# A change to a kernel

A Trainium2 kernel in raw Bass. Each change is traced through the code before it is run; then its result is given, and at the end why.

## The inputs

From the reference program:

~~~python
kernel_name = 'mk_conv_attn_hybrid_d2_conv_nhwc256_r4_900e4d'
~~~

The reference program's inputs, by name, type and shape:

~~~text
x: float32 [16, 56, 56, 64]
L0_conv_gamma: float32 [1, 1, 1, 64]
L0_conv_beta: float32 [1, 1, 1, 64]
L1_attn_gamma: float32 [64]
L1_attn_beta: float32 [64]
L1_ffn_router_w: float32 [8, 64]
L1_ffn_w1: float32 [8, 64, 64]
L1_ffn_b1: float32 [8, 64]
L1_ffn_w2: float32 [8, 64, 64]
L1_ffn_b2: float32 [8, 64]
~~~

## The kernel

This version passes the check below. Parts that the changes do not touch are left out, as marked.

~~~python
import concourse.bass as bass
from concourse import mybir
from contextlib import ExitStack
H = 2
BLK = 64
NB = 7
CH = NB * BLK
TAIL = (NB - 1) * BLK
MOVES = 2 * H
C = 64
# ... lines 11 to 16 stand in the diff
ITERS = 5
EPS_W = 1e-5
EPS_LN = 1e-5
SLOT2 = [0, 1, 0, 1, 0, 1, 2]
SLOT3 = [0, 1, 2, 0, 1, 2, 3]
NX = 4
ROUTE_GEXP = 3
OUTSIDE = 16384.0
def hybrid_kernel(nc, x, g0, b0, g1, b1v, rw, w1, b1, w2, b2, k_eye, k_fold, k_group, k_block, k_band,
                  k_rank, k_sel, out):
    f32, bf16, f32r = mybir.dt.float32, mybir.dt.bfloat16, mybir.dt.float32r
    ALU, ACT, AX = mybir.AluOpType, mybir.ActivationFunctionType, mybir.AxisListType
    IMGS, HH, WW, _ = x.shape
    NP = IMGS // H
    TOK = HH * WW
    CPI = TOK // CH
    G = NP * CPI
    N = IMGS * TOK
    PTOK = H * TOK // 128
# ... lines 36 to 45 left out
    with ctx:
        def sb(name, shape, dt=f32):
            return ctx.enter_context(nc.sbuf_tensor(name, shape, dt))
        def pb(name, shape):
            return ctx.enter_context(nc.psum_tensor(name, shape, f32))
# ... lines 51 to 57 stand in the diff
        selector = sb("selector", [128, H * 4 * 128], bf16)
        outside = sb("outside", [KEYS, 4 * H * BLK], bf16)
# ... lines 60 to 66 stand in the diff
        w1_lo = sb("w1_lo", [128, E * C], f32r)
# ... lines 68 to 74 stand in the diff
        logits = sb("logits", [128, NB * CPI, E])
        def carve(at, shape, dt=f32, rows=128, base=arena, size=ARENA):
            n = 1
            for d in shape:
                n *= d
            cols = n if dt != bf16 else (n + 1) // 2
            assert at[0] + cols <= size, (at, n)
            view = base[0:rows, at[0]:at[0] + cols]
            at[0] += cols
            if dt != f32:
                view = view.bitcast(dt)
            if len(shape) == 2:
                view = view.rearrange("p (a b) -> p a b", a=shape[0])
            if len(shape) == 3:
                view = view.rearrange("p (a b c) -> p a b c", a=shape[0], b=shape[1])
            return view
        x1 = carve([0], [NX, PTOK * C], base=resid, size=G * CH)
        at = [4 * CH]
        colsum = carve(at, [NP, C])
        colsum2 = carve(at, [2, C])
        gram = carve(at, [C])
        srow = carve(at, [C])
        scol = carve(at, [1])
        outer = carve(at, [C])
        psig = carve(at, [2, C])
        pq = carve(at, [2, C])
        p15 = carve(at, [C])
        covd = carve(at, [C])
        small1 = carve(at, [16])
# ... lines 104 to 111 stand in the diff
        block = carve(at, [64])
        gam0 = carve(at, [C], rows=64)
        at = [0]
        x2 = carve(at, [4, CH])
        keys_t = carve(at, [7, CH + 2 * WIN])
        qry = carve(at, [3, NB, H * BLK])
        at = [ARENA - 3 * NB * CPI * E]
        pick = carve(at, [3, NB * CPI * E]).rearrange("p k (t e) -> p k t e", e=E)
        at3 = [0]
        tn_in = carve(at3, [2, H * CH], rows=64)
        hid = carve(at3, [2, H * CH])
        gated = carve(at3, [2, H * CH])
# ... lines 124 to 145 stand in the diff
        p2 = pb("p2", [128, 512])
        p34 = pb("p34", [128, 2, 512])
        p56 = pb("p56", [128, 2, 512])
        p7 = pb("p7", [128, 512])
        s_const, s_weights, s_x1 = sem("consts_in"), sem("weights_in"), [sem(f"x1_in{i}") for i in range(NX)]
        s_x1p = {n: [sem(f"x1_piece_in{n}_{i}") for i in range(3)] for n in (0, NP - 1)}
        s_zero, s_prep, s_prep_pool = sem("zeroed"), sem("prep_done"), sem("prep_pool")
        s_gram, s_colsum = sem("gram_done"), sem("colsum_done")
        s_cd, s_cp, s_ca = sem("chain_dve"), sem("chain_pe"), sem("chain_act")
        s_x2 = [sem(f"x2_in{i}") for i in range(7)]
        s_xt, s_xts, s_y, s_ys, s_yb = sem("xt"), sem("xt_copied"), sem("y"), sem("y_copied"), sem("yb")
        s_v, s_w, s_ln, s_r, s_n = sem("norm_steps"), sem("norm_var"), sem("norm_log"), sem("norm_rsqrt"), sem("norm_newton")
# ... lines 158 to 165 stand in the diff
        s_ti = [sem(f"tn_in{i}") for i in range(2)]
        s_hi, s_lo, s_cs, s_cpt = sem("tn_hi"), sem("tn_lo"), sem("comb_steps"), sem("comb_parts")
        s_ct, s_cts, s_ctd = sem("comb_t"), sem("comb_t_copied"), sem("comb_t_doubled")
        s_h, s_g, s_c, s_gm = sem("hidden"), sem("gelu"), sem("weights_spread"), sem("gated")
        s_l2, s_y3s, s_tt, s_fin = sem("second_layer"), sem("expert_sum_copied"), sem("back_t"), sem("fin")
        s_out = [sem(f"stored{i}") for i in range(2)]
        def wait(eng, s, n):
            if not isinstance(n, int) or n > 0:
                eng.wait_ge(s, n)
        def walk(eng, step, period, chunks, skew, after=lambda c: None):
# ... lines 176 to 189 left out
        def prv(c, d):
            return (c - d) % CPI
        def norms(has):
            lo = 0 if has(0) else 1 if has(3) else 2
            hi = 3 if has(4) else 2 if has(3) else 1
            return lo, hi
        def route_image(g, c):
            im = g // 7 - (1 if c == 6 else 2)
            return im if 0 <= im < NP - 1 and c != 5 else None
        blk = ctx.enter_context(nc.Block())
        @blk.sync
        def _(sp):
            def load(n):
                pieces = PIECES if n in s_x1p else [(0, PTOK * C)]
                for k, (lo, hi) in enumerate(pieces):
                    sp.dma_start(x1[:, n % NX, lo:hi], x_pairs[n][:, lo:hi])\
                      .then_inc(s_x1[n % NX] if k == len(pieces) - 1 else s_x1p[n][k], 16)
            for n in range(NX):
# ... lines 208 to 219 stand in the diff
                load(n)
            def step(g, c, has):
                if has(0):
                    wait(sp, s_xt, g - 2)
                    for tile, tokens in pieces(x_tokens, g, x2[:, SLOT3[c], :]):
                        sp.dma_start(tile, tokens).then_inc(s_x2[c], 16)
            walk(sp, step, 7, G, 0)
            sp.wait_ge(s_xt, G)
            def step3(g, c, has):
                if has(0):
                    wait(sp, s_hi, g - 1)
                    wait(sp, s_lo, g - 1)
                    sp.dma_start(tn_in[:, c, :].rearrange("p (h n) -> p h n", h=H),
                                 spill[g].rearrange("(h p) n -> p h n", h=H)).then_inc(s_ti[c], 16)
                if has(2):
                    wait(sp, s_fin, g - 1)
                    for tile, tokens in pieces(out_tokens, g - 2, fin[:, c, :]):
                        sp.dma_start(tokens, tile).then_inc(s_out[c], 16)
            for c in range(2):
                sp.wait_ge(s_sp[c], 16)
                step3(c, c, lambda d: d == 0)
            for k in range(3):
                spilled = sum(1 for c in range(7) if SLOT2[c] == k) * NP
                sp.wait_ge(s_sp[k], 16 * spilled)
            sp.wait_ge(s_s, G)
# ... lines 245 to 249 left out
            for c in range(2):
                sp.wait_ge(s_out[c], 16 * MOVES * (G // 2))
        @blk.gpsimd
        def _(pool):
            v = nc.gpsimd
            for dst, src in ((w1_f[0:64, :].rearrange("d (e f) -> d e f", e=E), w1.rearrange("e d f -> d e f")),
                             (w1_f[64:128, :].rearrange("d (e f) -> d e f", e=E), w1.rearrange("e d f -> d e f")),
                             (w2_s[:, :, :], w2.rearrange("(j e) f d -> (e f) j d", e=2)),
                             (b1_s[:, :], b1.rearrange("(j e) f -> (e f) j", e=2))):
# ... lines 259 to 264 stand in the diff
            v.memset(white[:, :, :], 0.0)
            v.memset(ones, 1.0)
            v.memset(v_s[:, :, :, :], 1.0).then_inc(s_zero, 1)
            pool.wait_ge(s_zero, 1)
            for h in range(H):
                pool.dma_start(router[64 * h:64 * h + 64, h, :], rw.rearrange("e c -> c e"),
# ... lines 271 to 291 stand in the diff
                v.tensor_copy(b2_p[r:r + 64, k, :], bias_p[r:r + 64, p, 0:H * C]).then_inc(s_prep_pool, 1)
                n += 1
                pool.wait_ge(s_prep_pool, n)
# ... lines 295 to 301 stand in the diff
            v.memset(qry, 0.0)
            v.memset(keys_t[:, 0, 0:WIN], 0.0)
            v.memset(keys_t[:, 6, WIN + CH:], 0.0).then_inc(s_zero, 1)
            def step(g, c, has):
# ... lines 306 to 312 stand in the diff
                    sl = SLOT2[cq]
                    wait(pool, s_t, q + 1)
# ... lines 315 to 321 stand in the diff
                    wait(pool, s_tn, q + 1)
                    v.tensor_tensor(resid[:, bass.ds(q * CH, CH)], t_s[:, sl].rearrange("p b c -> p (b c)"),
                                    tn_s[:, sl].rearrange("p b c -> p (b c)"), ALU.add).then_inc(s_res, 1)
            def after(c):
                if c == 2:
                    pool.wait_ge(s_s, G)
                    v.memset(ct_s, 0.0)
                    v.memset(cparts, 0.0).then_inc(s_zero, 1)
            walk(pool, step, 7, G, 5, after)
        @blk.scalar
# ... lines 332 to 338 stand in the diff
            act.wait_ge(s_ca, 2)
            a.activation(small1[0:64, 4:5], small1[0:64, 3:4], ACT.Exp, scale=-0.5).then_inc(s_ca, 1)
            act.wait_ge(s_cd, 4)
            def step(g, c, has):
                if has(0):
                    wait(act, s_xt, g + 1)
                    wait(act, s_y, g)
                    a.activation(xt_s[:, :], p01[:, 0, 0:CH], ACT.Identity, bias=neg_mean[:, :]).then_inc(s_xts, 1)
                if has(6):
                    q, cq = g - 6, prv(c, 6)
                    wait(act, s_l, q + 1)
                    if cq == 0:
                        before = q // 7 - 1 if isinstance(q, int) else cur["period"] - 1
                        if not isinstance(before, int) or before >= 0:
                            wait(act, s_top, before * 17 + 1)
                    a.activation(logits[:, cq * NB:(cq + 1) * NB, :], p2[:, CH:CH + NB * E].rearrange("p (b e) -> p b e", b=NB),
# ... lines 355 to 362 stand in the diff
                    wait(act, s_s, q - 1)
                    if isinstance(q, int) and q == 0:
                        act.wait_ge(s_zero, 2)
                    if cq < 6:
                        a.activation(keys_t[:, cq + 1, 0:WIN], p2[:, CH - WIN:CH], ACT.Copy)
                    if cq > 0:
                        a.activation(keys_t[:, cq - 1, WIN + CH:], p2[:, 0:WIN], ACT.Copy)
                    a.activation(keys_t[:, cq, WIN:WIN + CH], p2[:, 0:CH], ACT.Copy).then_inc(s_kts, 1)
                    for h in range(H):
                        r = slice(64 * h, 64 * h + 64)
                        last = a.activation(qry[r, SLOT2[cq], :, 64 * h:64 * h + 64], p2[r, 0:CH].rearrange("p (b q) -> p b q", b=NB), ACT.Copy)
                    last.then_inc(s_xnts, 1)
                if has(3):
# ... lines 376 to 382 stand in the diff
                    wait(act, s_vt, q + 1)
                    wait(act, s_o, q)
                    a.activation(v_s[:, :, :, 0:C].rearrange("p b h c -> p (b h) c"),
                                 p56[0:KEYS].rearrange("p a (n c) -> p (a n) c", c=C)[:, 0:NB * H, :], ACT.Copy).then_inc(s_vs, 1)
                if has(5):
                    q, sl = g - 5, SLOT2[prv(c, 5)]
                    wait(act, s_tnt, q + 1)
                    wait(act, s_l, q - 1)
                    if not isinstance(q, int) or q >= 2:
                        uses = sum(1 for k in range(prv(c, 5)) if SLOT2[k] == sl)
                        per = sum(1 for k in range(7) if SLOT2[k] == sl)
                        image = q // 7 if isinstance(q, int) else cur["i"](prv(c, 5))
                        wait(act, s_sp[sl], 16 * (image * per + uses))
                    a.activation(tnt_s[:, sl, :], p01[:, 0, 0:CH], ACT.Copy).then_inc(s_tnts, 1)
                    wait(act, s_tnts, q + 1)
                    act.dma_start(spill[q], tnt_s[:, sl, :]).then_inc(s_sp[sl], 16)
                im = image_routed(g, c)
                if c == ROUTE_GEXP and im is not None:
                    wait(act, s_gap, im + 1)
                    a.activation(top[:, 3, :], top[:, 2, :], ACT.Exp).then_inc(s_gexp, 1)
                lo, hi = norms(has)
                if lo < hi:
                    wait(act, s_w, g + 1)
                    a.activation(sm[:, 6, lo:hi, :], sm[:, 4, lo:hi, :], ACT.Ln, scale=1.0 / C).then_inc(s_ln, 1)
                    wait(act, s_ln, g + 1)
                    a.activation(sm[:, 7, lo:hi, :], sm[:, 6, lo:hi, :], ACT.Exp, scale=-0.5).then_inc(s_r, 1)
# ... lines 409 to 429 left out
            def double(g, c):
                wait(act, s_cts, g + 1)
                wait(act, s_l2, 4 * (g - 1))
                a.activation(ct_s[H * CP:, c, :], ct_s[0:H * CP, c, :], ACT.Copy).then_inc(s_ctd, 1)
            def high(g, c, n):
                wait(act, s_ti[c], 16 * n)
                wait(act, s_h, 4 * (g - 1))
                a.activation(thl[0:64, c], tn_in[:, c].rearrange("p (h n) -> p h n", h=H), ACT.Copy).then_inc(s_hi, 1)
            def step3(g, c, has, i, first=0):
# ... lines 439 to 441 left out
                if has(1):
                    wait(act, s_l2, 4 * g)
                    wait(act, s_tt, g - 1)
                    a.activation(y3, p2[:, 0:CH], ACT.Copy).then_inc(s_y3s, 1)
# ... lines 446 to 452 left out
            for c in range(7):
                step(G + c, c, lambda d, c=c: d > c)
                if c == 3:
                    act.wait_ge(s_t2, G)
                    high(0, 0, 1)
                    a.preload_act_table_set("gelu_and_others")
                if c == 4:
                    act.wait_ge(s_zero, 3)
# ... lines 461 to 476 left out
        def _(dve):
            v = nc.vector
            n_cd = [0]
            def link(ins):
                n_cd[0] += 1
                ins.then_inc(s_cd, 1)
                dve.wait_ge(s_cd, n_cd[0])
            for n in range(NP):
                if n in s_x1p:
                    for k in range(3):
                        dve.wait_ge(s_x1p[n][k], 16)
                dve.wait_ge(s_x1[n % NX], 16 * (n // NX + 1))
                v.tensor_reduce(colsum[:, n, :], x1[:, n % NX, :].rearrange("p (t c) -> p c t", c=C), AX.X, ALU.add).then_inc(s_colsum, 1)
            dve.wait_ge(s_colsum, NP)
# ... lines 491 to 496 stand in the diff
            v.tensor_copy(gram[0:64], p34[0:64, 0, 0:C])
            link(v.tensor_copy(gram[64:128], p34[64:128, 0, C:2 * C]))
            dve.wait_ge(s_cp, 1)
            v.tensor_copy(scol, p2[:, C:C + 1])
            link(v.tensor_copy(srow, p2[:, 0:C]))
            v.tensor_scalar(neg_mean[:, :], scol, -1.0 / N, None, ALU.mult)
            link(v.tensor_scalar(outer, srow, scol, -1.0 / N, ALU.mult, ALU.mult))
            link(v.tensor_tensor(outer, outer, p2[:, 2 * C:3 * C], ALU.add))
            link(v.tensor_tensor(outer, outer, block, ALU.mult))
# ... lines 506 to 514 left out
            for it in range(ITERS - 1):
                dve.wait_ge(s_cp, 3 + 2 * it)
                v.tensor_scalar(p15[0:64], psig[0:64, 0, :], 1.5, None, ALU.mult)
                link(v.tensor_copy(pq[0:64].rearrange("p a b -> p (a b)"), p2[0:64, 0:2 * C]))
                dve.wait_ge(s_cp, 4 + 2 * it)
                link(v.scalar_tensor_tensor(psig[0:64, 0, :], p7[0:64, 0:C], -0.5, p15[0:64], ALU.mult, ALU.add))
            dve.wait_ge(s_ca, 3)
            link(v.tensor_tensor(small1[0:64, 5:6], small1[0:64, 0:1], small1[0:64, 4:5], ALU.mult))
            link(v.scalar_tensor_tensor(small1[0:64, 6:7], small1[0:64, 5:6], -0.5, small1[0:64, 4:5], ALU.mult, ALU.mult))
            link(v.scalar_tensor_tensor(small1[0:64, 7:8], small1[0:64, 6:7], 1.5, small1[0:64, 4:5], ALU.add, ALU.mult))
            link(v.tensor_scalar(rmat[0:64], psig[0:64, 0, :], small1[0:64, 7:8], None, ALU.mult))
# ... lines 526 to 534 stand in the diff
                    wait(dve, s_gexp, im + 1)
                else:
                    wait(dve, s_top, im * 17 + (k + 1 if k < 12 else k))
                val = pick[:, 2]
                r = 0 if k < 6 else 1
                def over_e(x):
                    return x.unsqueeze(2).to_broadcast([128, T, E])
                if k in (0, 6):
                    ins = v.tensor_reduce(top[:, r, :], val, AX.X, ALU.max)
                if k in (1, 7):
                    ins = v.tensor_tensor(pick[:, r], val, over_e(top[:, r, :]), ALU.is_equal)
                if k in (2, 8):
                    ins = v.tensor_tensor(pick[:, r], pick[:, r], rank[:, :].unsqueeze(1).to_broadcast([128, T, E]), ALU.mult)
                if k in (3, 9):
                    ins = v.tensor_reduce(top[:, 4, :], pick[:, r], AX.X, ALU.max)
                if k in (4, 10):
                    ins = v.tensor_tensor(pick[:, r], pick[:, r], over_e(top[:, 4, :]), ALU.is_equal)
                if k == 5:
                    ins = v.scalar_tensor_tensor(val, pick[:, 0], -1e30, val, ALU.mult, ALU.add)
                if k == 11:
                    v.tensor_tensor(top[:, 2, :], top[:, 1, :], top[:, 0, :], ALU.subtract).then_inc(s_gap, 1)
                    return
                if k == 12:
                    ins = v.tensor_scalar(top[:, 0, :], top[:, 3, :], 1.0, None, ALU.add)
                if k == 13:
                    ins = v.reciprocal(top[:, 1, :], top[:, 0, :])
                if k == 14:
                    ins = v.tensor_tensor(top[:, 2, :], top[:, 3, :], top[:, 1, :], ALU.mult)
                if k == 15:
                    ins = v.tensor_tensor(pick[:, 0], pick[:, 0], over_e(top[:, 1, :]), ALU.mult)
# ... lines 565 to 605 stand in the diff
                routed = None if im is None or c == 5 else 3 * ((c + 1) % 7)
                if routed is not None:
                    route(im, routed)
                    route(im, routed + 1)
                if has(6) and prv(c, 6) == 6:
                    wait(dve, s_ls, g - 5)
                    v.tensor_copy(pick[:, 2], logits[:, :, :]).then_inc(s_top, 1)
                if lo < hi:
                    wait(dve, s_r, g + 1)
                    v.tensor_tensor(sm[:, 8, lo:hi, :], sm[:, 4, lo:hi, :], sm[:, 7, lo:hi, :], ALU.mult).then_inc(s_n, 1)
                    wait(dve, s_n, g * 3 + 1)
                    v.scalar_tensor_tensor(sm[:, 8, lo:hi, :], sm[:, 8, lo:hi, :], -0.5 / C, sm[:, 7, lo:hi, :], ALU.mult, ALU.mult).then_inc(s_n, 1)
                    wait(dve, s_n, g * 3 + 2)
                    v.scalar_tensor_tensor(sm[:, 9, lo:hi, :], sm[:, 8, lo:hi, :], 1.5, sm[:, 7, lo:hi, :], ALU.add, ALU.mult).then_inc(s_n, 1)
# ... lines 620 to 628 stand in the diff
                    for b in range(NB):
                        last = v.scalar_tensor_tensor(t_s[:, sl3, b, :], o_s[:, b, 0:C], sm[:, 9, 1, b:b + 1], gam1[:, :],
                                                      ALU.mult, ALU.mult)
                    last.then_inc(s_t, 1)
                if routed is not None:
                    route(im, routed + 2)
# ... lines 635 to 643 stand in the diff
                step(g, g % 7, lambda d, g=g: d <= g)
            with dve.Fori(2, G // 7) as i:
                cur["period"] = i
                for c in range(7):
                    step(i * 7 + c, c, lambda d: True)
            def ct_copy(g, c):
                wait(dve, s_ct, g + 1)
                v.tensor_copy(ct_s[0:H * CP, c, :], p7[0:H * CP, 0:CH]).then_inc(s_cts, 1)
            def low(g, c):
                wait(dve, s_hi, g + 1)
# ... lines 654 to 661 stand in the diff
                else:
                    wait(dve, s_cs, g * 4 + k)
                if k == 1:
                    v.tensor_tensor(cr, src, parts[:, 0], ALU.subtract).then_inc(s_cs, 1)
                if k == 2:
                    v.tensor_copy(parts[:, 1], cr).then_inc(s_cs, 1)
                if k == 3:
                    v.tensor_tensor(cf, cr, parts[:, 1], ALU.subtract).then_inc(s_cs, 1)
                if k == 4:
                    v.tensor_copy(parts[:, 2], cf).then_inc(s_cpt, 1)
            def gate(g, c, j):
# ... lines 673 to 676 left out
                v.tensor_tensor(gated[:, j % 2, :].rearrange("p (h n) -> p h n", h=H),
                                hid[:, j % 2, :].rearrange("p (h n) -> p h n", h=H),
                                p01[:, :, 0:CH], ALU.mult).then_inc(s_gm, 1)
# ... lines 680 to 698 left out
            def finish(q, cq):
                wait(dve, s_tt, q + 1)
                stored(dve, q, cq)
                v.tensor_tensor(fin[:, cq, :], p7[:, 0:CH], resid[:, bass.ds(q * CH, CH)], ALU.add).then_inc(s_fin, 1)
            def stored(eng, q, cq):
                if isinstance(q, int):
                    wait(eng, s_out[cq], 16 * MOVES * (q // 2))
                else:
                    wait(eng, s_out[cq], 16 * MOVES * cur["fin"])
            for c in range(7):
# ... lines 709 to 711 left out
                if c == 3:
                    dve.wait_ge(s_zero, 3)
# ... lines 714 to 732 left out
        def _(pe):
            t = nc.tensor
            def flip(dst, src, weights, width=BLK, blocks=range(NB)):
                for b in blocks:
                    for h in range(H):
                        last = t.matmul(dst[64 * h:64 * h + 64, b * width:(b + 1) * width], src[:, b * BLK:(b + 1) * BLK],
# ... lines 739 to 744 left out
            def from_paired(dst, src, weights, width, bias=None):
                alone = bias is None
                if not alone:
                    t.matmul(dst[:, 0:NB * width], ones_h[:, :], bias[:, :], start=True, stop=False)
                for b in range(NB // 2):
                    t.matmul(dst[:, b * 2 * width:(b + 1) * 2 * width], src[:, b * 128:(b + 1) * 128], weights,
                             start=alone, stop=alone)
                for h in range(H):
                    last = t.matmul(dst[64 * h:64 * h + 64, (NB - 1) * width:NB * width], src[:, (NB - 1) * BLK:CH],
# ... lines 754 to 759 stand in the diff
                        lo, hi = k * 2 * C - (n - 2 * m) * PTOK * C, (k + 1) * 2 * C - (n - 2 * m) * PTOK * C
                        for p in range(3):
                            if n in s_x1p and lo <= PIECES[p][0] < hi:
                                pe.wait_ge(s_x1p[n][p], 16)
                        if lo <= (PIECES[3][0] if n in s_x1p else 0) < hi:
                            pe.wait_ge(s_x1[n % NX], 16 * (n // NX + 1))
                    tile = two[:, k * 2 * C:(k + 1) * 2 * C]
                    last = t.matmul(p34[:, 0, 0:2 * C], tile, tile, start=(m == 0 and k == 0),
# ... lines 768 to 774 stand in the diff
            t.matmul(p2[:, C:C + 1], colsum2.rearrange("p a b -> p (a b)"), ones[:, 0:1], start=True, stop=True)
            t.matmul(p2[:, 2 * C:3 * C], fold, gram, start=True, stop=True).then_inc(s_cp, 1)
            pe.wait_ge(s_x2[0], 16 * MOVES)
            to_paired(p01[:, 0], x2[:, 0, :]).then_inc(s_xt, 1)
            pe.wait_ge(s_cd, 9)
            t.matmul(p7[0:64, 0:1], group, small1[0:64, 1:2], start=True, stop=True).then_inc(s_cp, 1)
            for it in range(ITERS - 1):
                pe.wait_ge(s_cd, 14 + 2 * it)
                t.matmul(p2[0:64, 0:2 * C], psig[0:64, 0, :], psig[0:64].rearrange("p a b -> p (a b)"),
                         start=True, stop=True).then_inc(s_cp, 1)
                pe.wait_ge(s_cd, 15 + 2 * it)
                t.matmul(p7[0:64, 0:C], pq[0:64, 0, :], pq[0:64, 1, :], start=True, stop=True).then_inc(s_cp, 1)
            pe.wait_ge(s_cd, 14 + 2 * (ITERS - 1) + 5)
            t.matmul(p2[:, 0:C], fold[0:64, :], rmat[0:64], start=True, stop=True).then_inc(s_cp, 1)
            def step(g, c, has):
                if has(0) and not (isinstance(g, int) and g == 0):
                    pe.wait_ge(s_x2[c], 16 * MOVES * ((g // 7 if isinstance(g, int) else cur["i"]) + 1))
                    wait(pe, s_tnts, g - 5)
                    to_paired(p01[:, 0], x2[:, SLOT3[c], :]).then_inc(s_xt, 1)
                if has(6):
                    q, sl = g - 6, SLOT2[prv(c, 6)]
# ... lines 796 to 808 stand in the diff
                    wait(pe, s_xn, q + 1)
                    wait(pe, s_xnts, q)
                    wait(pe, s_ls, g - 5)
                    to_paired(p2, xn_s[:, :, :].rearrange("p b c -> p (b c)")).then_inc(s_xnt, 1)
                if has(3):
# ... lines 814 to 816 left out
                    wait(pe, s_t, q)
                    for cell in range(NB):
                        for half in range(2):
                            b, h = (cell // 2 * 2 + half, cell % 2) if cell < NB - 1 else (cell, half)
                            last = t.matmul(p7[64 * half:64 * half + 64, cell * (C + 1):(cell + 1) * (C + 1)],
                                            prob[:, b, 64 * h:64 * h + 64], v_s[:, b, h, :], start=True, stop=True)
                    last.then_inc(s_o, 1)
                if has(2):
                    q, cq = g - 2, prv(c, 2)
                    wait(pe, s_kts, q + 2 if has(1) else q + 1)
                    wait(pe, s_vs, q)
                    for b in range(NB):
                        last = t.transpose(p56[0:KEYS, b // 4, (b % 4) * 128:(b % 4 + 1) * 128],
                                           keys_t[:, cq, b * BLK:b * BLK + KEYS], eye[:, :])
                    last.then_inc(s_vt, 1)
                if has(5):
                    q, sl = g - 5, SLOT2[prv(c, 5)]
                    wait(pe, s_tn, q + 1)
# ... lines 835 to 838 left out
                    to_paired(p01[:, 0], tn_s[:, sl].rearrange("p b c -> p (b c)")).then_inc(s_tnt, 1)
                if has(2):
                    q, cq = g - 2, prv(c, 2)
                    wait(pe, s_xnts, q + 2 if has(1) else q + 1)
                    wait(pe, s_p, q)
                    for k, blocks in enumerate((range(4), range(4, NB))):
                        t.matmul(p34[0:KEYS, k, 0:128 * len(blocks)], eye_h[0:KEYS, 0:KEYS], outside[:, 0:128 * len(blocks)],
                                 start=True, stop=False)
                        for b in blocks:
                            last = t.matmul(p34[0:KEYS, k, (b % 4) * 128:(b % 4 + 1) * 128],
                                            keys_t[:, cq, b * BLK:b * BLK + KEYS], qry[:, SLOT2[cq], b, :],
                                            start=False, stop=b == blocks[-1])
                    last.then_inc(s_s, 1)
# ... lines 852 to 858 left out
            def comb_t(g, c):
# ... lines 860 to 864 left out
                for h in range(H):
                    last = t.matmul(p7[CP * h:CP * h + CP, (NB - 1) * BLK:CH], cparts[:, c, (NB - 1) * CP:NB * CP],
                                    eye_h[:, 64 * h:64 * h + 64], start=True, stop=True)
                last.then_inc(s_ct, 1)
            def first_layer(g, c, j):
# ... lines 870 to 874 left out
                for k, w in enumerate((w1_hi, w1_lo)):
                    for h in range(H):
                        last = t.matmul(bank[:, h, 0:CH], w[:, 128 * j:128 * (j + 1)], thl[:, c, h, :],
                                        start=(k == 0), stop=(k == 1))
                last.then_inc(s_h, 1)
            def spread(g, c, j):
# ... lines 881 to 884 left out
                for h in range(H):
                    last = t.matmul(p01[:, h, 0:CH], selector[:, (4 * h + j) * 128:(4 * h + j + 1) * 128],
                                    ct_s[:, c, :], start=True, stop=True)
                last.then_inc(s_c, 1)
            def second_layer(g, c, j):
# ... lines 890 to 897 left out
                for h in range(H):
                    last = t.matmul(p2[64 * h:64 * h + 64, 0:CH], w2_s[:, j, :], gated[:, j % 2, h * CH:(h + 1) * CH],
                                    start=False, stop=(j == 3))
                last.then_inc(s_l2, 1)
            def back(g, more):
# ... lines 903 to 905 left out
                to_paired(p7, y3).then_inc(s_tt, 1)
# ... lines 907 to 922 left out
            for c in range(7):
                step(G + c, c, lambda d, c=c: d > c)
                if c == 4:
                    pe.wait_ge(s_t, G)
# ... lines 927 to 932 left out
            pe.wait_ge(s_ys, G)
# ... lines 934 to 978 left out
~~~

## The check

Each version is built for the chip and then run in the instruction-level simulator with its race detector on. The run must end, and the outputs must be finite and agree with the reference within bounds. A version can fail by a data race, a semaphore race, a deadlock, NaN or inf, wrong values, a read of memory that it has not written, or a refusal by the build. The simulator fills memory that was never written with NaN and refuses most reads of bytes that still belong to an earlier tile. The race detector takes semaphore waits and drains, with what follows from them, as order. Queue order serves between TensorE's matmuls and transposes, except in the row-tile case below; on another engine it does not order a compute instruction's write after an earlier compute instruction's read, whatever the distance. It also counts as data races, when nothing orders them, two engines on one PSUM bank and 32-partition quadrant, reads included; two matmuls from different row tiles of one tiling mode into one bank and quadrant; and two Pool instructions in which different Q7 cores both read or both write the same 16 partitions, the cores being counted from each operand's start partition. A wait on an engine's compute instruction covers its earlier compute instructions. Most reads of SBUF or PSUM bytes last written under another tensor's name are refused, padding included.

## Change 1, to the kernel above

~~~diff
--- before.py
+++ after.py
@@ -11,6 +11,7 @@
 WIN = 16
 KEYS = BLK + 2 * WIN
 E = 8
+EM = E + 1
 PARTS = 3
 CP = 32
 M_GROUP = 16
@@ -51,7 +52,7 @@
         def sem(name):
             return ctx.enter_context(nc.semaphore(name))
         resid = sb("resid", [128, G * CH])
-        comb = sb("comb", [128, G * NB * E])
+        comb = sb("comb", [128, G * NB * EM])
         eye = sb("eye", [128, 128])
         band = sb("band", [KEYS, BLK])
         rank = sb("rank", [128, E])
@@ -60,7 +61,7 @@
         eye_h = sb("eye_h", [128, 128], bf16)
         gam1 = sb("gam1", [128, C])
         bet1 = sb("bet1", [128, C])
-        white = sb("white", [128, H, C])
+        white = sb("white", [128, H, C + 1])
         router = sb("router", [128, H, E])
         neg_mean = sb("neg_mean", [128, 1])
         w1_hi = sb("w1_hi", [128, E * C], f32r)
@@ -68,7 +69,7 @@
         w2_s = sb("w2_s", [128, 4, C])
         b1_s = sb("b1_s", [128, 4])
         b2_p = sb("b2_p", [128, 2, H * C], bf16)
-        bet0_rows = sb("bet0_rows", [128, CH], bf16)
+        bet0_rows = sb("bet0_rows", [128, NB * (C + 1)], bf16)
         ones_h = sb("ones_h", [128, 128], bf16)
         ARENA = 9016
         arena = sb("arena", [128, ARENA])
@@ -104,8 +105,9 @@
         rmat = carve(at, [C])
         sel_f = carve(at, [H * 4 * 128])
         w1_f = carve(at, [E * C])
-        bias_f = carve(at, [(H + 1) * C])
-        bias_p = carve(at, [PARTS, (H + 1) * C], bf16)
+        bias_f = carve(at, [H * C + C + 1])
+        bias_p = carve(at, [PARTS, H * C + C + 2], bf16)
+        wmean = carve(at, [4])
         fold = carve(at, [128])
         ones = carve(at, [128])
         group = carve(at, [64], rows=64)
@@ -124,22 +126,22 @@
         y3 = carve(at3, [CH])
         fin = carve(at3, [2, CH])
         ct_s = carve(at3, [2, CH], bf16)
-        cf = carve(at3, [NB, E])
-        cr = carve(at3, [NB, E])
+        cf = carve(at3, [NB, EM])
+        cr = carve(at3, [NB, EM])
         cparts = carve(at3, [2, NB * CP], bf16)
-        with nc.sbuf_tensor("yb", [128, CPI, CH], f32) as yb:
+        with nc.sbuf_tensor("yb", [128, CPI, NB, C + 1], f32) as yb:
             pass
         thl = sb("thl", [128, 2, H, CH], f32r)
-        sb("yb_tail", [128, (CPI - 2 * H) * CH])
+        sb("yb_tail", [128, (CPI - 2 * H) * CH + CPI * NB])
         xt_s = sb("xt_s", [128, CH])
         xn_s = sb("xn_s", [128, NB, C])
         v_s = sb("v_s", [KEYS, NB, H, C + 1])
         prob = sb("prob", [KEYS, NB, H * BLK])
-        sq = sb("sq", [128, NB, C + 1])
+        sq = sb("sq", [128, 2, NB, C + 1])
         t_s = sb("t_s", [128, 3, NB, C])
         tn_s = sb("tn_s", [128, 3, NB, C])
         tnt_s = sb("tnt_s", [128, 3, CH])
-        st = sb("st", [128, 2, NB, 6])
+        st = sb("st", [128, NB, 6])
         sm = sb("sm", [128, 10, 3, NB])
         top = sb("top", [128, 5, NB * CPI])
         p01 = pb("p01", [128, 2, 512])
@@ -158,8 +160,9 @@
         s_red, s_xn = sem("pv_squares_summed"), sem("xn")
         s_xnt, s_kts, s_xnts = sem("xn_t"), sem("keys_copied"), sem("keys_and_queries_copied")
         s_vt, s_vs, s_s, s_p, s_o = sem("v"), sem("v_copied"), sem("scores"), sem("probs"), sem("pv")
-        s_sq, s_t = sem("pv_squared"), sem("t_scaled")
-        s_t2, s_tn = sem("t2"), sem("tn")
+        s_sqy, s_sq, s_t = sem("y_squared"), sem("pv_squared"), sem("t_scaled")
+        s_ws, s_wc, s_bc = sem("weight_sums"), sem("weights_centered"), sem("bias_centered")
+        s_t2, s_tn, s_mr = sem("t2"), sem("tn"), sem("mean_scaled")
         s_res, s_tnt, s_tnts, s_l, s_ls = sem("resid"), sem("tn_t"), sem("tn_t_copied"), sem("logits"), sem("logits_copied")
         s_sp = [sem(f"spilled{i}") for i in range(3)]
         s_top, s_gap, s_gexp, s_comb = sem("top_steps"), sem("top_gap"), sem("top_exp"), sem("combined")
@@ -208,12 +211,17 @@
                 load(n)
             for dst, src in ((eye[:, :], k_eye), (fold, k_fold), (group, k_group),
                              (block, k_block), (band[:, :], k_band),
-                             (rank[:, :], k_rank.partition_broadcast(128)), (sel_f[:, :], k_sel),
+                             (rank[:, :], k_rank.partition_broadcast(128)),
                              (gam0, g0.rearrange("a b c d -> (a b c d)").partition_broadcast(64)),
-                             (bias_f[:, H * C:], b0.rearrange("a b c d -> (a b c d)").partition_broadcast(128)),
+                             (bias_f[:, H * C:H * C + C], b0.rearrange("a b c d -> (a b c d)").partition_broadcast(128)),
                              (gam1[:, :], g1.partition_broadcast(128)),
                              (bet1[:, :], b1v.partition_broadcast(128))):
                 sp.dma_start(dst, src).then_inc(s_const, 16)
+            sp.wait_ge(s_zero, 1)
+            for h in range(H):
+                for p in range(PARTS):
+                    r = CP * h + E * p
+                    sp.dma_start(sel_f[r + p:r + p + E, :], k_sel[r:r + E, :]).then_inc(s_const, 16)
             for n in range(NX, NP):
                 sp.wait_ge(s_gram, n + 1 - NX)
                 sp.wait_ge(s_colsum, n + 1 - NX)
@@ -259,6 +267,7 @@
                 pool.dma_start(dst, src, allow_slow_non_contiguous=True).then_inc(s_weights, 16)
             v.memset(router[:, :, :], 0.0)
             v.memset(bias_f[:, 0:H * C], 0.0)
+            v.memset(sel_f, 0.0)
             v.memset(bet0_rows[:, :], 0.0)
             v.memset(b2_p[:, :, :], 0.0)
             v.memset(ones_h[:, :], 1.0)
@@ -271,21 +280,23 @@
                                allow_slow_non_contiguous=True).then_inc(s_weights, 16)
                 for d in range(2):
                     for p in range(PARTS):
-                        r = H * CP * d + CP * h + E * p
+                        r = H * CP * d + CP * h + EM * p
                         pool.dma_start(bias_f[r:r + E, C * h:C * h + C], b2).then_inc(s_weights, 16)
-            pool.wait_ge(s_weights, 16 * (4 + H * (1 + 2 * PARTS)))
-            pool.wait_ge(s_const, 16 * 11)
+                        pool.dma_start(bias_f[r + E:r + EM, C * h:C * h + C], k_sel[0:1, 0:C]).then_inc(s_weights, 16)
+            pool.wait_ge(s_weights, 16 * (4 + H * (1 + 4 * PARTS)))
+            pool.wait_ge(s_const, 16 * 16)
+            pool.wait_ge(s_bc, 3)
             n = 0
             v.tensor_copy(selector[:, :], sel_f)
             v.tensor_copy(eye_h[:, :], eye[:, :])
             v.tensor_scalar(outside[:, :].rearrange("p (n q) -> p n q", q=BLK),
                             band[:, :].unsqueeze(1).to_broadcast([KEYS, 4 * H, BLK]), -1.0, OUTSIDE, ALU.add, ALU.mult)
             for p in range(PARTS):
-                v.tensor_copy(bias_p[:, p, :], bias_f).then_inc(s_prep_pool, 1)
+                v.tensor_copy(bias_p[:, p, 0:H * C + C + 1], bias_f).then_inc(s_prep_pool, 1)
                 n += 1
                 pool.wait_ge(s_prep_pool, n)
                 if p < PARTS - 1:
-                    v.tensor_tensor(bias_f, bias_f, bias_p[:, p, :], ALU.subtract).then_inc(s_prep_pool, 1)
+                    v.tensor_tensor(bias_f, bias_f, bias_p[:, p, 0:H * C + C + 1], ALU.subtract).then_inc(s_prep_pool, 1)
                     n += 1
                     pool.wait_ge(s_prep_pool, n)
             for p, (r, k) in enumerate(((0, 0), (64, 0), (0, 1))):
@@ -295,7 +306,7 @@
             for p in range(PARTS):
                 r = slice(32 * p, 32 * p + 1)
                 v.tensor_copy(bet0_rows[r, :].rearrange("p (b c) -> p b c", b=NB),
-                              bias_p[r, p, H * C:].unsqueeze(1).to_broadcast([1, NB, C])).then_inc(s_prep_pool, 1)
+                              bias_p[r, p, H * C:H * C + C + 1].unsqueeze(1).to_broadcast([1, NB, C + 1])).then_inc(s_prep_pool, 1)
                 n += 1
                 pool.wait_ge(s_prep_pool, n)
             pool.wait_ge(s_prep, 1)
@@ -306,7 +317,7 @@
                 if has(1):
                     q, cq = g - 1, prv(c, 1)
                     wait(pool, s_xn, g + 1 if has(0) else G)
-                    ybc = yb[:, cq].rearrange("p (b c) -> p b c", b=NB)
+                    ybc = yb[:, cq, :, 0:C]
                     v.tensor_tensor(ybc, ybc, bet1[:, :].unsqueeze(1).to_broadcast([128, NB, C]), ALU.add).then_inc(s_yb, 1)
                 if has(3):
                     q, cq = g - 3, prv(c, 3)
@@ -315,7 +326,7 @@
                     wait(pool, s_yb, q + 1)
                     if has(4):
                         wait(pool, s_tn, q)
-                    v.tensor_tensor(t_s[:, sl], t_s[:, sl], yb[:, cq].rearrange("p (b c) -> p b c", b=NB),
+                    v.tensor_tensor(t_s[:, sl], t_s[:, sl], yb[:, cq, :, 0:C],
                                     ALU.add).then_inc(s_t2, 1)
                 if has(4):
                     q, sl = g - 4, SLOT2[prv(c, 4)]
@@ -332,7 +343,7 @@
         def _(act):
             a = nc.scalar
             a.preload_act_table_set("natural_log_exp_and_others")
-            act.wait_ge(s_weights, 16 * (4 + H * (1 + 2 * PARTS)))
+            act.wait_ge(s_wc, 1)
             a.activation(w1_hi[:, :], w1_f, ACT.Copy).then_inc(s_ca, 1)
             act.wait_ge(s_cd, 10)
             a.activation(small1[0:64, 3:4], small1[0:64, 0:1], ACT.Ln).then_inc(s_ca, 1)
@@ -355,8 +366,12 @@
                                  ACT.Copy).then_inc(s_ls, 1)
                 if has(0):
                     wait(act, s_y, g + 1)
+                    wait(act, s_w, g)
+                    y_s = p01[:, 1, 0:NB * (C + 1)].rearrange("p (b c) -> p b c", b=NB)
+                    a.activation(sq[:, 0], y_s, ACT.Square).then_inc(s_sqy, 1)
                     wait(act, s_t2, g - 6)
-                    a.activation(yb[:, c, :], p01[:, 1, 0:CH], ACT.Copy).then_inc(s_ys, 1)
+                    wait(act, s_tn, g - 6)
+                    a.activation(yb[:, c], y_s, ACT.Copy).then_inc(s_ys, 1)
                 if has(1):
                     q, cq = g - 1, prv(c, 1)
                     wait(act, s_xnt, q + 1)
@@ -376,7 +391,7 @@
                     q = g - 3
                     wait(act, s_o, q + 1)
                     wait(act, s_w, g)
-                    a.activation(sq[:, :, :], p7[:, 0:NB * (C + 1)].rearrange("p (b c) -> p b c", b=NB),
+                    a.activation(sq[:, 1], p7[:, 0:NB * (C + 1)].rearrange("p (b c) -> p b c", b=NB),
                                  ACT.Square).then_inc(s_sq, 1)
                 if has(2):
                     q = g - 2
@@ -491,6 +506,19 @@
             for k in range(2):
                 last = v.tensor_reduce(colsum2[:, k, :], colsum.rearrange("p n c -> p c n"), AX.X, ALU.add)
             link(last)
+            dve.wait_ge(s_const, 16 * 10)
+            v.tensor_reduce(wmean[:, 2:3], bias_f[:, H * C:H * C + C], AX.X, ALU.add).then_inc(s_bc, 1)
+            dve.wait_ge(s_bc, 1)
+            v.tensor_scalar(bias_f[:, H * C + C:], wmean[:, 2:3], 1.0 / C, None, ALU.mult).then_inc(s_bc, 1)
+            dve.wait_ge(s_bc, 2)
+            v.tensor_scalar(bias_f[:, H * C:H * C + C], bias_f[:, H * C:H * C + C], bias_f[:, H * C + C:], None,
+                            ALU.subtract).then_inc(s_bc, 1)
+            dve.wait_ge(s_ws, 1)
+            v.scalar_tensor_tensor(w1_f, p01[:, 0, 0:E * C], -0.5 / C, w1_f, ALU.mult, ALU.add).then_inc(s_wc, 1)
+            for h in range(H):
+                r = slice(64 * h, 64 * h + 64)
+                v.scalar_tensor_tensor(router[r, h, :], p01[r, 1, h * E:(h + 1) * E], -1.0 / C, router[r, h, :],
+                                       ALU.mult, ALU.add).then_inc(s_wc, 1)
             dve.wait_ge(s_ca, 1)
             v.tensor_tensor(w1_lo[:, :], w1_f, w1_hi[:, :].bitcast(f32), ALU.subtract)
             dve.wait_ge(s_gram, NP)
@@ -526,9 +554,14 @@
             link(v.tensor_tensor(rmat[0:64], rmat[0:64], gam0, ALU.mult))
             dve.wait_ge(s_cp, 3 + 2 * (ITERS - 1))
             dve.wait_ge(s_zero, 1)
-            v.tensor_copy(white[0:64, 0, :], p2[0:64, 0:C])
+            link(v.tensor_reduce(wmean[:, 0:1], p2[:, 0:C], AX.X, ALU.add))
+            link(v.tensor_scalar(wmean[:, 1:2], wmean[:, 0:1], 1.0 / C, None, ALU.mult))
+            for h in range(H):
+                r = slice(64 * h, 64 * h + 64)
+                v.tensor_copy(white[r, h, C:], wmean[r, 1:2])
+                last = v.tensor_scalar(white[r, h, 0:C], p2[r, 0:C], wmean[r, 1:2], None, ALU.subtract)
             dve.wait_ge(s_prep_pool, 4 * PARTS - 1)
-            v.tensor_copy(white[64:128, 1, :], p2[64:128, 0:C]).then_inc(s_prep, 1)
+            last.then_inc(s_prep, 1)
             T = NB * CPI
             def route(im, k):
                 if k == 12:
@@ -565,41 +598,39 @@
                 if k == 16:
                     ins = v.tensor_tensor(pick[:, 1], pick[:, 1], over_e(top[:, 2, :]), ALU.mult)
                 if k == 17:
-                    v.tensor_tensor(comb[:, bass.ds(im * (T * E), T * E)].rearrange("p (t e) -> p t e", e=E),
+                    v.tensor_tensor(comb[:, bass.ds(im * (T * EM), T * EM)].rearrange("p (t e) -> p t e", e=EM)[:, :, 0:E],
                                     pick[:, 0], pick[:, 1], ALU.add).then_inc(s_comb, 1)
                     return
                 ins.then_inc(s_top, 1)
             def step(g, c, has):
                 lo, hi = norms(has)
-                ybc = yb[:, c].rearrange("p (b c) -> p b c", b=NB)
                 sl3, sl4 = SLOT2[prv(c, 3)], SLOT2[prv(c, 4)]
                 o_s = p7[:, 0:NB * (C + 1)].rearrange("p (b c) -> p b c", b=NB)
-                ab = slice(0 if has(0) else 1, 2 if has(4) else 1)
-                two = slice(0 if has(0) else 2, 3 if has(4) else 1, 2)
                 if has(0):
-                    wait(dve, s_ys, g + 1)
-                    for b in range(NB):
-                        last = v.bn_stats(st[:, 0, b, :], ybc[:, b, :])
+                    wait(dve, s_sqy, g + 1)
+                if has(3):
+                    wait(dve, s_sq, g - 2)
+                if has(0) or has(3):
+                    of = slice(0 if has(0) else 1, 2 if has(3) else 1)
+                    v.tensor_reduce(sm[:, 0, of, :], sq[:, of, :, 0:C], AX.X, ALU.add).then_inc(s_red, 1)
+                    wait(dve, s_red, g + 1)
+                if has(0):
+                    last = v.tensor_scalar(sm[:, 4, 0, :], sm[:, 0, 0, :], C * EPS_LN, None, ALU.add)
+                if has(3):
+                    last = v.scalar_tensor_tensor(sm[:, 4, 1, :], sq[:, 1, :, C], C * EPS_LN, sm[:, 0, 1, :], ALU.mult, ALU.add)
                 if has(4):
                     wait(dve, s_t2, g - 3)
                     for b in range(NB):
-                        last = v.bn_stats(st[:, 1, b, :], t_s[:, sl4, b, :])
-                if lo < hi:
+                        last = v.bn_stats(st[:, b, :], t_s[:, sl4, b, :])
                     last.then_inc(s_v, 1)
-                    wait(dve, s_v, g * 3 + 1)
-                    v.tensor_tensor(sm[:, 0, two, :], st[:, ab, :, 1], st[:, ab, :, 4], ALU.add)
-                    v.tensor_tensor(sm[:, 1, two, :], st[:, ab, :, 1], st[:, ab, :, 4], ALU.subtract)
-                    v.scalar_tensor_tensor(sm[:, 2, two, :], st[:, ab, :, 2], C * EPS_LN, st[:, ab, :, 5], ALU.add, ALU.add).then_inc(s_v, 1)
-                    wait(dve, s_v, g * 3 + 2)
-                    v.tensor_scalar(sm[:, 3, two, :], sm[:, 0, two, :], 0.5, None, ALU.mult)
-                    v.tensor_tensor(sm[:, 4, two, :], sm[:, 1, two, :], sm[:, 1, two, :], ALU.mult).then_inc(s_v, 1)
-                    wait(dve, s_v, g * 3 + 3)
-                    last = v.scalar_tensor_tensor(sm[:, 4, two, :], sm[:, 4, two, :], C / 4.0, sm[:, 2, two, :], ALU.mult, ALU.add)
-                if has(3):
-                    wait(dve, s_sq, g - 2)
-                    v.tensor_reduce(sm[:, 0, 1, :], sq[:, :, 0:C], AX.X, ALU.add).then_inc(s_red, 1)
-                    wait(dve, s_red, g - 2)
-                    last = v.scalar_tensor_tensor(sm[:, 4, 1, :], sq[:, :, C], C * EPS_LN, sm[:, 0, 1, :], ALU.mult, ALU.add)
+                    wait(dve, s_v, (g - 4) * 3 + 1)
+                    v.tensor_tensor(sm[:, 0, 2, :], st[:, :, 1], st[:, :, 4], ALU.add)
+                    v.tensor_tensor(sm[:, 1, 2, :], st[:, :, 1], st[:, :, 4], ALU.subtract)
+                    v.scalar_tensor_tensor(sm[:, 2, 2, :], st[:, :, 2], C * EPS_LN, st[:, :, 5], ALU.add, ALU.add).then_inc(s_v, 1)
+                    wait(dve, s_v, (g - 4) * 3 + 2)
+                    v.tensor_tensor(sm[:, 4, 2, :], sm[:, 1, 2, :], sm[:, 1, 2, :], ALU.mult).then_inc(s_v, 1)
+                    wait(dve, s_v, (g - 4) * 3 + 3)
+                    last = v.scalar_tensor_tensor(sm[:, 4, 2, :], sm[:, 4, 2, :], C / 4.0, sm[:, 2, 2, :], ALU.mult, ALU.add)
                 if lo < hi:
                     last.then_inc(s_w, 1)
                 im = route_image(g, c) if isinstance(g, int) else cur["period"] - (1 if c == 6 else 2)
@@ -620,9 +651,9 @@
                     wait(dve, s_n, g * 3 + 3)
                 if has(0):
                     wait(dve, s_xnt, g)
-                    for b in range(NB):
-                        last = v.tensor_scalar(xn_s[:, b, :], ybc[:, b, :], sm[:, 3, 0, b:b + 1], sm[:, 9, 0, b:b + 1],
-                                               ALU.subtract, ALU.mult)
+                    wait(dve, s_ys, g + 1)
+                    last = v.tensor_tensor(xn_s[:, :, :], yb[:, c, :, 0:C],
+                                           sm[:, 9, 0, :].unsqueeze(2).to_broadcast([128, NB, C]), ALU.mult)
                     last.then_inc(s_xn, 1)
                 if has(3):
                     wait(dve, s_res, g - 4)
@@ -635,9 +666,11 @@
                 if has(4):
                     wait(dve, s_res, g - 5)
                     wait(dve, s_tnt, g - 5)
-                    for b in range(NB):
-                        last = v.tensor_scalar(tn_s[:, sl4, b, :], t_s[:, sl4, b, :], sm[:, 3, 2, b:b + 1], sm[:, 9, 2, b:b + 1],
-                                               ALU.subtract, ALU.mult)
+                    v.scalar_tensor_tensor(sm[:, 3, 2, :], sm[:, 0, 2, :], -0.5, sm[:, 9, 2, :], ALU.mult, ALU.mult).then_inc(s_mr, 1)
+                    v.tensor_tensor(tn_s[:, sl4], t_s[:, sl4], sm[:, 9, 2, :].unsqueeze(2).to_broadcast([128, NB, C]), ALU.mult)
+                    wait(dve, s_mr, g - 3)
+                    last = v.tensor_tensor(comb[:, bass.ds((g - 4) * (NB * EM), NB * EM)].rearrange("p (b e) -> p b e", e=EM)[:, :, E],
+                                           yb[:, prv(c, 4), :, C], sm[:, 3, 2, :], ALU.add)
                     last.then_inc(s_tn, 1)
             cur = {}
             for g in range(14):
@@ -654,8 +687,8 @@
                 v.tensor_tensor(thl[64:128, c], tn_in[:, c].rearrange("p (h n) -> p h n", h=H),
                                 thl[0:64, c].bitcast(f32), ALU.subtract).then_inc(s_lo, 1)
             def parts_step(g, c, k):
-                src = comb[:, bass.ds(g * (NB * E), NB * E)].rearrange("p (b e) -> p b e", b=NB)
-                parts = cparts[:, c].rearrange("p (b k e) -> p k b e", b=NB, k=CP // E)
+                src = comb[:, bass.ds(g * (NB * EM), NB * EM)].rearrange("p (b e) -> p b e", b=NB)
+                parts = cparts[:, c].rearrange("p (b n) -> p b n", b=NB)[:, :, 0:PARTS * EM].rearrange("p b (k e) -> p k b e", k=PARTS)
                 if k == 0:
                     wait(dve, s_ct, g - 1)
                     v.tensor_scalar(parts[:, 0], src, 1.0, None, ALU.mult).then_inc(s_cs, 1)
@@ -754,6 +787,12 @@
                                     weights[:, h * width:(h + 1) * width], start=alone, stop=True)
                 return last
             for m in range(NP // 2):
+                if m == 2:
+                    pe.wait_ge(s_weights, 16 * (4 + H * (1 + 4 * PARTS)))
+                    pe.wait_ge(s_zero, 1)
+                    t.matmul(p01[:, 0, 0:E * C], ones, w1_f, start=True, stop=True)
+                    t.matmul(p01[:, 1, 0:H * E], ones, router[:, :, :].rearrange("p h e -> p (h e)"),
+                             start=True, stop=True).then_inc(s_ws, 1)
                 two = x1[:, 2 * m % NX:2 * m % NX + 2, :].rearrange("p a f -> p (a f)")
                 for k in range(PTOK):
                     for n in range(2 * m, 2 * m + 2):
@@ -768,7 +807,7 @@
                                     stop=(m == NP // 2 - 1 and k == PTOK - 1))
                     if k in (PTOK // 2, PTOK - 1):
                         last.then_inc(s_gram, 1)
-            pe.wait_ge(s_const, 16 * 11)
+            pe.wait_ge(s_const, 16 * 16)
             pe.wait_ge(s_zero, 1)
             pe.wait_ge(s_cd, 2)
             t.matmul(p2[:, 0:C], ones, colsum2[:, 0, :], start=True, stop=True)
@@ -796,13 +835,15 @@
                     wait(pe, s_tnts, q + 1)
                     wait(pe, s_xnts, min(g - 1, G) if isinstance(g, int) else g - 1)
                     wait(pe, s_ls, q)
+                    if not isinstance(q, int) or q == 0:
+                        wait(pe, s_wc, 1 + H)
                     from_paired(p2[:, CH:], tnt_s[:, sl, :], router[:, :, :].rearrange("p h e -> p (h e)"), E).then_inc(s_l, 1)
                 if has(0):
                     if isinstance(g, int) and g == 0:
                         pe.wait_ge(s_prep, 1)
                     wait(pe, s_ys, g)
                     wait(pe, s_xts, g + 1)
-                    from_paired(p01[:, 1], xt_s[:, :], white[:, :, :].rearrange("p h c -> p (h c)"), C,
+                    from_paired(p01[:, 1], xt_s[:, :], white[:, :, :].rearrange("p h c -> p (h c)"), C + 1,
                                 bias=bet0_rows).then_inc(s_y, 1)
                 if has(1):
                     q = g - 1
~~~

### Trace

1. Hunks in order.
- `EM = 9`; `comb`, `white`, `bet0_rows` widen; `bias_f` is 193 columns, `bias_p` [3, 194] bf16, `wmean` [4] is new in the arena.
- `yb` gains column C; `sq` gets two planes, `st` loses one; new `s_sqy`, `s_ws`, `s_wc`, `s_bc`, `s_mr`.
- SP: ten constant DMAs, a wait on `s_zero`, six `sel_f` DMAs, all on `s_const`.
- Pool: `sel_f` memset, stride-9 bias rows, ones rows from `k_sel`, waits 16*16 and `s_bc` 3, new slices of `yb`.
- ACT: waits `s_wc`; squares y out of p01 bank 1, then copies 65-wide cells.
- DVE: centres `bias_f`, `w1_f`, `router` and `white`; moves `s_prep`; new statistics; writes `comb` column E.
- PE: sums weights into p01 at m == 2; `s_const` 256; `s_wc` 3 before logits; width C+1.

2. Space. The temporaries run from 1792: 721 columns after `colsum` to `small1`, then 64+1024+512+193+291+4+128+128+64+64+64, in all 3257 plus 64*NP. With NP = 16 the end is 6073, below 9016. `bias_p` has 582 bf16 in 291 words, an even fit. A y bank holds 7*65 = 455 of 512 fp32, and the weight sum holds exactly 512.

3. Selector layout. r = 32h + 8p goes to rows r+p = 32h + 9p. `cparts` takes 27 of 32 columns in the same order, and the bias rows use 64d + 32h + 9p, ending at 64+32+18+8 = 122. These agree. The ones row needs `k_sel[0, 0:64]` to be 1; its contents are not printed, but expert 0 of j = 0 occupies those columns.

4. Is the algebra intact? `ones` over 128 partitions sums the doubled `w1_f` to twice the column sum, and -0.5/C corrects it. `router` has one nonzero half per h, so -1/C is right. The variance of centred y is its sum of squares over C. `tn_s` omits mean*rstd, which centred weights cancel downstream. The residual needs y's mean minus mean(t')*rstd, and `comb` column E holds `yb[..., C]` plus -0.5*(two half means)*rstd. Values come out as intended.

5. Who orders `bias_f` columns 128:192 for DVE? They are written by the eighth SP DMA of the list (eye, fold, group, block, band, rank, gam0, bias). DVE has `dve.wait_ge(s_const, 16 * 10)` and then reduces them. SP issues ten DMAs with +16 each, waits only for `s_zero` 1, which Pool raises after memsets, and issues six more with +16 on the same `s_const`.
Nothing makes SP wait for the ten to land. The Trainium skill's page on DMA says that completion is not FIFO per issuing engine, and that two DMAs in flight on one semaphore let a later one's engine completions fill an earlier one's count.
With eye, fold, group, block, band, rank, gam0, gam1 and bet1 landed, 144 is reached; one `sel_f` DMA brings 160 while the bias DMA is still in flight. So, by its count alone, different increments can meet the wait. The final total is 256, so Pool's and PE's waits at 256 have no such choice, but DVE's 160 is an intermediate value. The first three pieces of a split `x1` load have separate semaphores, `s_x1p`. This may be a semaphore race, with a possible data race on `bias_f` behind it; DVE's earlier waits for the later `x1` loads are not weighed here.

6. The other new semaphores. `s_bc` 1, 2, 3 and `s_wc` 1, 2, 3 come from DVE alone, in its order. ACT waits for `s_wc` 1 before `w1_hi`. `s_weights` totals 4 + 2*(1 + 4*3) = 30 DMAs: 4 + 2 router + 12 + 12. All its waits use the total.

7. p01 reuse: PE rewrites p01 bank 0 by `to_paired` after `s_cd` 2, the gram copy's link, issued on DVE after the centring reads. That wait covers the reads.

8. `s_prep`. Before, the copy that incremented it stood after `dve.wait_ge(s_prep_pool, 11)`. Now `last` is the white `tensor_scalar`, issued before that wait, and `last.then_inc(s_prep, 1)` attaches to it. Thus `s_prep` can reach 1 with Pool still writing `bet0_rows`. PE at g = 0 waits for `s_prep` 1, `s_xts` 1, and earlier `s_const` 256, `s_zero` 1 and `s_cd`; none follows Pool's three `bet0_rows` copies. `from_paired(..., bias=bet0_rows)` reads them unordered. This is a fault, a data race, later in the program.

9. Steady state. `s_red` rises once a step, to g+1, through G+2. `s_v` rises three times per has(4) step: at g = 4 waits are 1, 2, 3; at g = 14, 31, 32, 33. `s_w` is raised through G+3, where has(4) sets `last`. ACT rewrites `sq[:, 0]` only after `s_w` g. The `yb` slot of chunk g-7 is free after `s_tn` g-6. `sm[:, 3, 2]` is rewritten after the step's `s_n` waits, which cover the previous `comb` addition. `comb` offset (g-4)*63 matches im*441 + c*63. No cycle appears: ACT's square needs only `s_y` g+1 and DVE's previous step.

10. Weighing. Two suspects stand: the wait at 160 that later DMAs may help to meet, and the early `s_prep` that leaves `bet0_rows` unordered between Pool and PE. The first lies earlier, in the preparation phase before the gram wait; the second is met only at the first y matmul. The forecast is failure, first as a semaphore race on `s_const`, with the data race on `bet0_rows` as the main alternative.

Verdict before the run: it fails with a semaphore race (chance of passing: 5 in 100).

### Result

The version failed with a data race.

~~~text
RaceCondition: Single-core race (core 0)
READ(bet0_rows) without proper synchronization with prior op WRITE(bet0_rows) which is Pool instruction #56, but this READ is only synchronized with Pool instructions through #17.
Prior Instruction I-451 :  PL TensorCopy wait:S[prep_pool]>=8 out=[dt.bfloat16@bet0_rows_set:[[455, 1], [1, 455]]] in=[dt.bfloat16@arena_set+9764:[[18032, 1], [0, 7], [1, 65]]]  update:S[prep_pool]++1
Current Instruction I-3755 :  PE Matmult wait:S[xt_copied]>=1 out=[dt.float32@p01_set+512:[[1024, 128], [1, 455]]] in=[dt.bfloat16@bet0_rows_set:[[455, 128], [1, 455]], dt.bfloat16@ones_h_set:[[128, 128], [1, 128]]] start_tensor_calc=True stop_tensor_calc=False tile_size=(128, 128) tile_position=(0, 0) 
~~~

## Trying a fix

Step 8 found it: Pool #56, I-451, is a `bet0_rows` copy; PE I-3755 is the bias matmul, synchronized only through Pool #17. The `s_prep_pool` wait must precede the white writes that carry `s_prep`. Step 5's open question on `s_const` is closed by an SP wait.

~~~diff
--- before.py
+++ after.py
@@ -219,4 +219,5 @@
                 sp.dma_start(dst, src).then_inc(s_const, 16)
             sp.wait_ge(s_zero, 1)
+            sp.wait_ge(s_const, 16 * 10)
             for h in range(H):
                 for p in range(PARTS):
@@ -555,4 +556,5 @@
             dve.wait_ge(s_cp, 3 + 2 * (ITERS - 1))
             dve.wait_ge(s_zero, 1)
+            dve.wait_ge(s_prep_pool, 4 * PARTS - 1)
             link(v.tensor_reduce(wmean[:, 0:1], p2[:, 0:C], AX.X, ALU.add))
             link(v.tensor_scalar(wmean[:, 1:2], wmean[:, 0:1], 1.0 / C, None, ALU.mult))
@@ -561,5 +563,4 @@
                 v.tensor_copy(white[r, h, C:], wmean[r, 1:2])
                 last = v.tensor_scalar(white[r, h, 0:C], p2[r, 0:C], wmean[r, 1:2], None, ALU.subtract)
-            dve.wait_ge(s_prep_pool, 4 * PARTS - 1)
             last.then_inc(s_prep, 1)
             T = NB * CPI
~~~

Pool reaches `s_prep_pool` 11 before it waits on `s_prep`, so the moved wait closes no cycle, and `s_prep` now follows all three `bet0_rows` copies. The six `sel_f` increments become ordered after the ten counted at 160, which land without them. No total or space changes. The remaining risk is a later hidden fault in the new statistics, the `comb` layout or the left-out lines; a pass is more likely than not. Chance of passing: 77 in 100.

The patched version passed the check.

The pass confirms that moving the `s_prep_pool` wait cures the reported race; the patched version was not run on a chip. The hunk on `s_const` was not tested alone. Against "the white writes that carry `s_prep`": only the last one carries it. The patch gives up overlap of both `wmean` steps and the `white` writes with Pool's copies, and of the `sel_f` loads with the ten constant DMAs. For the reported race it is enough that the `s_prep_pool` wait stands before the last `tensor_scalar` of the `white` loop.

## Why change 1 failed

A `then_inc` fires when the instruction that carries it completes, so it hands on only the waits that the engine met before that instruction. The rule follows from how semaphores are attached; the Trainium skill's overview says that engines run in parallel and synchronize only through them. Before the change, the `tensor_copy` to `white[64:128, 1, :]` carried `s_prep` and stood after the wait at 11.

The trace in hindsight. Step 8 found the reported pair, but step 10 ranked it second behind the `s_const` wait of step 5. DVE meets that wait in the preparation phase, yet the failing run got past it to the first y matmul and reported no race on `s_const`. At that wait DVE has already waited for the `x1` loads 4 to 7, which SP issues on the same queue after all sixteen `s_const` DMAs. Nor is the chip at risk there: the skill's page on DMA warns that in-flight DMAs sharing one semaphore can fill each other's count, but it also says that each engine's increment lands only after that engine's earlier writes, so the full counts of those 128-partition loads, on all 16 engines, show that the bias rows had landed. With the SP wait the later six increments follow the ten counted ones as well.

The reported fault was findable: its order is missing from the wait chain. In change 1 nothing places the six `sel_f` increments after DVE's wait at 160 or after the ten increments that it counts either, but DVE's waits for the later `x1` loads already cover the ten. Step 10's forecast of a semaphore race as the first report was wrong.

Step 2 took NP as 16. The message's offset 9764 in bf16 is word 4882, or `bias_p` at 4818 plus 64, which fits 4306 + 64*NP only for NP = 8. The end is then 5561, still below 9016, so the size conclusion of step 2 stands.

To carry over. When a change moves or replaces the instruction that carries a `then_inc`, check that every wait whose order the semaphore's waiters rely on still precedes that instruction, not merely the line that attaches the increment. Where a wait is for less than a semaphore's total, check that each increment it does not count is ordered after the wait or after the increments that it counts, or that the waiter's earlier waits already cover the counted ones.
